# A change to a kernel

A Trainium2 kernel in raw Bass. Each change is traced through the code before it is run; then its result is given, and at the end why.

## The inputs

From the reference program:

~~~python
kernel_name = 'mk_seq_postln_d1_jaxref_r4_e7b352'
~~~

The reference program's inputs, by name, type and shape:

~~~text
L0_attn_x: float32 [1, 4096, 256]
L0_attn_time_decay: float32 [256]
L0_attn_time_first: float32 [256]
L0_attn_time_mix_k: float32 [1, 1, 256]
L0_attn_time_mix_v: float32 [1, 1, 256]
L0_attn_time_mix_r: float32 [1, 1, 256]
L0_attn_Wk: float32 [256, 256]
L0_attn_Wv: float32 [256, 256]
L0_attn_Wr: float32 [256, 256]
L0_attn_Wo: float32 [256, 256]
L0_ffn_w_gate: int32 [768, 256]
L0_ffn_w_up: int32 [768, 256]
L0_ffn_w_down: int32 [256, 768]
~~~

## The kernel

This version passes the check below. Parts that the changes do not touch are left out, as marked.

~~~python
import concourse.bass as bass
from concourse import mybir
from contextlib import ExitStack
def rwkv_swiglu_kernel(nc: bass.Bass, xT: bass.AP, x: bass.AP, params: bass.AP, wk: bass.AP, wv: bass.AP,
                       wr: bass.AP, wo: bass.AP, wg: bass.AP, wu: bass.AP, wd: bass.AP, out: bass.AP):
    f32 = mybir.dt.float32
    f32r = mybir.dt.float32r
    i32 = mybir.dt.int32
    ALU = mybir.AluOpType
    ACT = mybir.ActivationFunctionType
    P = 128
# ... lines 12 to 18 stand in the diff
    NH = 3
    SCALE = 1.0 / 127.0
    EPS = 1e-5
    EXACT = 4096.0
    START = -1e38
    DECAY, FIRST, MIX = 0, 1, 2
    K, V, R = range(3)
    IN_NEW, IN_OLD, OUT_OLD, OUT_NEW = range(4)
    xT_v = xT.rearrange("(h p) t -> p h t", p=P)
    x_v = x.rearrange("(n p) c -> p n c", p=P)
    out_v = out.rearrange("(n p) c -> p n c", p=P)
    ctx = ExitStack()
    with ctx:
        def sb(name, shape, dt=f32):
            return ctx.enter_context(nc.sbuf_tensor(name, shape, dt))
        def ps(name, shape):
            return ctx.enter_context(nc.psum_tensor(name, shape, f32))
# ... lines 36 to 41 stand in the diff
        neg_decay = sb("neg_decay", [P, CH])
        eps = sb("eps", [P, 1])
        wkT = sb("wkT", [P, CH, C])
        wrT = sb("wrT", [P, CH, C])
        wvT = sb("wvT", [P, CH, C])
        woT = sb("woT", [P, CH, C])
        wg_i = sb("wg_i", [P, CH, H], i32)
        wu_i = sb("wu_i", [P, CH, H], i32)
        wd_i = sb("wd_i", [P, NM, C], i32)
        wg_r = sb("wg_r", [P, CH, H], f32r)
        wu_r = sb("wu_r", [P, CH, H], f32r)
        wd_r = sb("wd_r", [P, NM, C], f32r)
# ... lines 54 to 67 stand in the diff
        wts = sb("wts", [P, 4, CH, N])
        kv = sb("kv", [P, CH, N])
        num = sb("num", [P, CH, N])
        num2 = sb("num2", [P, CH, N])
        den = sb("den", [P, CH, N])
        rec = sb("rec", [P, CH, N])
        recv = sb("recv", [P, CH, N])
        rwkv = sb("rwkv", [P, CH, N])
        res1 = sb("res1", [P, NT, C])
        stats1 = sb("stats1", [P, NT, 6])
        mv1 = sb("mv1", [P, NT, 2])
        lnv1 = sb("lnv1", [P, NT])
        rstd1 = sb("rstd1", [P, NT])
        shift1 = sb("shift1", [P, NT])
        x1 = sb("x1", [P, NT, C])
        x1hi = sb("x1hi", [P, CH, N], f32r)
        x1lo = sb("x1lo", [P, CH, N], f32r)
        act = sb("act", [P, 2, N])
        hid = sb("hid", [P, NH, N])
        hhi = sb("hhi", [P, NM, N], f32r)
        hlo = sb("hlo", [P, NM, N], f32r)
        res2 = sb("res2", [P, NT, C])
        stats2 = sb("stats2", [P, NT, 6])
        mv2 = sb("mv2", [P, NT, 2])
        lnv2 = sb("lnv2", [P, NT])
        rstd2 = sb("rstd2", [P, NT])
        shift2 = sb("shift2", [P, NT])
        y = sb("y", [P, NT, C])
        bank_a = ps("bank_a", [P, 2, N])
        bank_b = ps("bank_b", [P, 2, N])
        bank_c = ps("bank_c", [P, 2, N])
        bank_d = ps("bank_d", [P, 2, N])
        attn = bank_b[:, :, :].rearrange("p b (n c) -> p (b n) c", c=C)
        ffn = bank_a[:, :, :].rearrange("p b (n c) -> p (b n) c", c=C)
        par_in = sem("par_in")
        proj_in = sem("proj_in")
        wo_in = sem("wo_in")
        ffn_in = sem("ffn_in")
        xt_in = sem("xt_in")
        xrow_in = sem("xrow_in")
        stored = sem("stored")
        decay_exp = sem("decay_exp")
        decay_ready = sem("decay_ready")
        consts_ready = sem("consts_ready")
        ident_zero = sem("ident_zero")
        ident_ready = sem("ident_ready")
# ... lines 114 to 123 stand in the diff
        k_ready = sem("k_ready")
        r_ready = sem("r_ready")
        v_ready = sem("v_ready")
        pmax_carried = sem("pmax_carried")
# ... lines 128 to 131 left out
        state_carried = sem("state_carried")
# ... lines 133 to 139 left out
        ln_ready = sem("ln_ready")
        rec_ready = sem("rec_ready")
        recv_ready = sem("recv_ready")
        gated = sem("gated")
        rwkv_ready = sem("rwkv_ready")
        attn_ready = sem("attn_ready")
        res1_ready = sem("res1_ready")
        stats1_ready = sem("stats1_ready")
        mv1_ready = sem("mv1_ready")
# ... lines 149 to 151 left out
        x1_ready = sem("x1_ready")
        x1T_ready = sem("x1T_ready")
        x1hi_ready = sem("x1hi_ready")
        x1lo_ready = sem("x1lo_ready")
# ... lines 156 to 159 left out
        hhi_ready = sem("hhi_ready")
        hlo_ready = sem("hlo_ready")
        hlo_last_ready = sem("hlo_last_ready")
        ffn_ready = sem("ffn_ready")
        res2_ready = sem("res2_ready")
        stats2_ready = sem("stats2_ready")
        mv2_ready = sem("mv2_ready")
# ... lines 167 to 169 left out
        y_ready = sem("y_ready")
# ... lines 171 to 190 stand in the diff
            load_xrow(0)
            sp.dma_start(woT[:, :, :], wo.rearrange("(h p) d -> p h d", p=P)).then_inc(wo_in, 16)
# ... lines 193 to 202 stand in the diff
            store(NC - 1)
            sp.wait_ge(stored, 16 * NC)
        @block.gpsimd
        def _(pool):
# ... lines 207 to 227 stand in the diff
                diff(c, 1)
# ... lines 229 to 231 left out
            def round_(j, ffn, nxt):
                if nxt and first(j):
                    mix_chunk(j + 1)
                if ffn:
                    for m in range(4):
                        low_part(j - 1, m)
                if not first(j):
                    numerator(j, 0)
                    numerator(j, 1)
                if ffn:
# ... lines 242 to 248 stand in the diff
            nc.gpsimd.memset(ident[:, :], 0.0).then_inc(ident_zero, 1)
            pool.wait_ge(ident_zero, 1)
# ... lines 251 to 263 stand in the diff
        @block.scalar
        def _(sc):
# ... lines 266 to 277 stand in the diff
                    for h in range(CH):
                        scale_dx(c, i, h)
            def norm1(c):
                sc.wait_ge(shift1_ready, c + 1)
# ... lines 282 to 290 stand in the diff
                    if not first(c):
# ... lines 292 to 332 stand in the diff
                    if ffn:
                        silu(j - 1, m)
                    if m == 0:
                        receptance(j, 0)
                    if ffn and m > 0:
# ... lines 338 to 349 stand in the diff
                    hid_high(j - 1, NM - 1)
# ... lines 351 to 356 stand in the diff
                if ffn:
                    rstd(j - 1, mv2, lnv2, rstd2, mv2_ready, lnv2_ready, rstd2_ready)
                rstd(j, mv1, lnv1, rstd1, mv1_ready, lnv1_ready, rstd1_ready)
                norm1(j)
                if nxt:
                    weights(j + 1, 0)
                x1_high(j, 0)
                x1_high(j, 1)
                if nxt:
                    weights(j + 1, 1)
            def exact_ffn_weights():
                sc.wait_ge(ffn_in, 48)
# ... lines 369 to 394 stand in the diff
                silu(NC - 1, m)
                if m > 0:
                    hid_high(NC - 1, m - 1)
                if m == 2:
                    norm2(NC - 2, range(NT))
# ... lines 400 to 507 stand in the diff
                dve.wait_ge(up_ready, c * NM + (m + 1))
                if m >= NH:
# ... lines 510 to 535 stand in the diff
                    if ffn:
# ... lines 537 to 558 left out
                if first(j):
# ... lines 560 to 564 left out
                if ffn:
                    last_low_part(j - 1)
                divide(j, 1)
                if ffn:
                    residual2(j - 1)
# ... lines 570 to 581 stand in the diff
                if ffn:
                    shift_rows2(j - 1)
                if nxt:
# ... lines 585 to 588 left out
                    exp_args(j + 1, 1, (IN_NEW, IN_OLD))
                x1_low(j, 0)
                x1_low(j, 1)
# ... lines 592 to 612 stand in the diff
            dve.wait_ge(decay_ready, 1)
# ... lines 614 to 616 left out
            gaps(0, 1)
# ... lines 618 to 644 stand in the diff
                        if not (isinstance(c, int) and c < 2):
                            pe.wait_ge(res2_ready, (c - 1) * 2)
                    elif i == V:
                        pe.wait_ge(num_parts, c * CH)
                for d in halves:
# ... lines 650 to 672 stand in the diff
            def gate_up(c, tiles, full):
                if 0 in tiles:
                    if first(c):
                        pe.wait_ge(gap_ready, 2 * CH)
                    elif not (isinstance(c, int) and c == NC - 1):
                        pe.wait_ge(gap_ready, c * CH + 2 * CH)
                for m in tiles:
                    for w, bank, ready in ((wg_f if full else wg_r, bank_a, gate_ready),
                                           (wu_f if full else wu_r, bank_b, up_ready)):
                        if not (first(c) and m < 2):
                            pe.wait_ge(act_ready if bank is bank_a else hid_ready, c * NM + (m - 1))
                        for part, part_ready in ((x1hi, x1hi_ready), (x1lo, x1lo_ready)):
# ... lines 685 to 692 stand in the diff
            def down(c, full):
                w = wd_f if full else wd_r
                pe.wait_ge(act_ready, c * NM + NM)
                for m in range(NM):
                    pe.wait_ge(hhi_ready, c * NM + (m + 1))
                    if m < NM - 1:
# ... lines 699 to 717 stand in the diff
            def round_(j, ffn, nxt):
                if ffn:
                    with pe.If(any_wide == 0):
# ... lines 721 to 755 stand in the diff
            with pe.Else():
                ffn_products(NC, True)
def kernel(**inputs):
# ... lines 759 to 764 left out
    xT[:, 1:] = x.T
    arrays = {
        "xT": xT,
        "x": x,
        "params": np.stack([a["attn_time_decay"], a["attn_time_first"], a["attn_time_mix_k"].reshape(-1),
                            a["attn_time_mix_v"].reshape(-1), a["attn_time_mix_r"].reshape(-1)])
                  .reshape(5, -1, 128).transpose(2, 0, 1),
        "wk": a["attn_Wk"].T, "wv": a["attn_Wv"].T, "wr": a["attn_Wr"].T, "wo": a["attn_Wo"].T,
        "wg": a["ffn_w_gate"].T, "wu": a["ffn_w_up"].T, "wd": a["ffn_w_down"].T,
# ... lines 774 to 782 left out
~~~

## The check

Each version is built for the chip and then run in the instruction-level simulator with its race detector on. The run must end, and the outputs must be finite and agree with the reference within bounds. A version can fail by a data race, a semaphore race, a deadlock, NaN or inf, wrong values, a read of memory that it has not written, or a refusal by the build. The simulator fills memory that was never written with NaN and refuses most reads of bytes that still belong to an earlier tile. The race detector takes semaphore waits and drains, with what follows from them, as order. Queue order serves between TensorE's matmuls and transposes, except in the row-tile case below; on another engine it does not order a compute instruction's write after an earlier compute instruction's read, whatever the distance. It also counts as data races, when nothing orders them, two engines on one PSUM bank and 32-partition quadrant, reads included; two matmuls from different row tiles of one tiling mode into one bank and quadrant; and two Pool instructions in which different Q7 cores both read or both write the same 16 partitions, the cores being counted from each operand's start partition. A wait on an engine's compute instruction covers its earlier compute instructions. Most reads of SBUF or PSUM bytes last written under another tensor's name are refused, padding included.

## Change 1, to the kernel above

~~~diff
--- before.py
+++ after.py
@@ -12,7 +12,7 @@
     T, C = x.shape
     H = wd.shape[0]
     N = 512
-    NC = T // N
+    NC = T // N + 1
     CH = C // P
     NT = N // P
     NM = H // P
@@ -36,6 +36,7 @@
         def sem(name):
             return ctx.enter_context(nc.semaphore(name))
         xt = sb("xt", [P, CH, N + 1])
+        xt0 = sb("xt0", [P, CH, N // 2 + 1])
         xrow = sb("xrow", [P, NT, C])
         par = sb("par", [P, 5, CH])
         decay = sb("decay", [P, CH])
@@ -54,14 +55,16 @@
         wg_f = wg_i[:, :, :].bitcast(f32)
         wu_f = wu_i[:, :, :].bitcast(f32)
         wd_f = wd_i[:, :, :].bitcast(f32)
-        neg_exact = sb("neg_exact", [P, 1])
-        excess = sb("excess", [P, 3, 2])
+        squares = sb("squares", [P, 6])
+        squares_max = sb("squares_max", [P, 1])
+        out_of_range = sb("out_of_range", [P, 1])
         ones = sb("ones", [P, 1])
-        excess_sum = sb("excess_sum", [1, 1])
         wide = sb("wide", [1, 1], i32)
         ident = sb("ident", [P, P])
         dx = sb("dx", [P, CH, N])
         mix = sb("mix", [P, 3, CH, N])
+        dx0 = sb("dx0", [P, CH, N // 2])
+        mix0 = sb("mix0", [P, 3, CH, N // 2])
         pmax = sb("pmax", [P, CH, N + 1])
         state = sb("state", [P, 2, CH, N + 1])
         gap = sb("gap", [P, CH, N])
@@ -114,10 +117,13 @@
         state_zero = sem("state_zero")
         ffn_w_ready = sem("ffn_w_ready")
         ffn_w_f32_ready = sem("ffn_w_f32_ready")
-        excess_ready = sem("excess_ready")
-        excess_total = sem("excess_total")
-        excess_reduced = sem("excess_reduced")
+        squares_ready = sem("squares_ready")
+        squares_max_ready = sem("squares_max_ready")
+        out_of_range_ready = sem("out_of_range_ready")
+        out_of_range_total = sem("out_of_range_total")
         wide_ready = sem("wide_ready")
+        dx0_ready = sem("dx0_ready")
+        mixed0 = sem("mixed0")
         dx_ready = sem("dx_ready")
         dx_scaled = sem("dx_scaled")
         mixed = sem("mixed")
@@ -171,20 +177,30 @@
         block = ctx.enter_context(nc.Block())
         def first(c):
             return isinstance(c, int) and c == 0
+        def steps(c):
+            return N // 2 if isinstance(c, int) and c in (0, NC - 1) else N
+        def start(c):
+            return 0 if first(c) else c * N - N // 2
+        def halved(c):
+            return N // steps(c)
         @block.sync
         def _(sp):
+            def rows(c):
+                return bass.ds(0 if first(c) else c * NT - NT // 2, steps(c) // P)
             def load_xt(c):
-                if not first(c):
-                    sp.wait_ge(mixed, c * (3 * CH))
-                sp.dma_start(xt[:, :, :], xT_v[:, :, bass.ds(c * N, N + 1)]).then_inc(xt_in, 16)
+                if not (isinstance(c, int) and c == 1):
+                    sp.wait_ge(mixed, (c - 1) * (3 * CH))
+                sp.dma_start(xt[:, :, 0:steps(c) + 1],
+                             xT_v[:, :, bass.ds(start(c), steps(c) + 1)]).then_inc(xt_in, 16)
             def load_xrow(c):
                 if not first(c):
                     sp.wait_ge(res1_ready, c * 2)
-                sp.dma_start(xrow[:, :, :], x_v[:, bass.ds(c * NT, NT), :]).then_inc(xrow_in, 16)
+                sp.dma_start(xrow[:, 0:steps(c) // P, :],
+                             x_v[:, rows(c), :]).then_inc(xrow_in, 16)
             def store(c):
                 sp.wait_ge(y_ready, c * NT + NT)
-                sp.dma_start(out_v[:, bass.ds(c * NT, NT), :], y[:, :, :]).then_inc(stored, 16)
-            load_xt(0)
+                sp.dma_start(out_v[:, rows(c), :], y[:, 0:steps(c) // P, :]).then_inc(stored, 16)
+            sp.dma_start(xt0[:, :, :], xT_v[:, :, 0:steps(0) + 1]).then_inc(xt_in, 16)
             sp.dma_start(wkT[:, :, :], wk.rearrange("(h p) d -> p h d", p=P)).then_inc(proj_in, 16)
             sp.dma_start(wrT[:, :, :], wr.rearrange("(h p) d -> p h d", p=P)).then_inc(proj_in, 16)
             sp.dma_start(wvT[:, :, :], wv.rearrange("(h p) d -> p h d", p=P)).then_inc(proj_in, 16)
@@ -193,10 +209,14 @@
             load_xt(1)
             load_xt(2)
             load_xrow(1)
-            with sp.Fori(3, NC) as c:
+            def loads_and_store(c):
                 load_xt(c)
                 load_xrow(c - 1)
                 store(c - 3)
+            loads_and_store(3)
+            with sp.Fori(4, NC - 1) as c:
+                loads_and_store(c)
+            loads_and_store(NC - 1)
             load_xrow(NC - 1)
             store(NC - 3)
             store(NC - 2)
@@ -207,21 +227,25 @@
             def diff(c, h):
                 if h == 0:
                     pool.wait_ge(xt_in, c * 16 + 16)
-                nc.gpsimd.tensor_tensor(dx[:, h, :], xt[:, h, 1:N + 1], xt[:, h, 0:N],
+                n = steps(c)
+                nc.gpsimd.tensor_tensor(dx[:, h, 0:n], xt[:, h, 1:n + 1], xt[:, h, 0:n],
                                         ALU.subtract).then_inc(dx_ready, 1)
             def mixing(c, i, h):
                 pool.wait_ge(dx_scaled, (c - 1) * (3 * CH) + (i * CH + h + 1))
-                nc.gpsimd.tensor_tensor(mix[:, i, h, :], mix[:, i, h, :], xt[:, h, 0:N],
+                n = steps(c)
+                nc.gpsimd.tensor_tensor(mix[:, i, h, 0:n], mix[:, i, h, 0:n], xt[:, h, 0:n],
                                         ALU.add).then_inc(mixed, 1)
             def numerator(c, h):
                 pool.wait_ge(num_parts, c * CH + (h + 1))
-                nc.gpsimd.tensor_tensor(num[:, h, :], num[:, h, :], num2[:, h, :],
+                n = steps(c)
+                nc.gpsimd.tensor_tensor(num[:, h, 0:n], num[:, h, 0:n], num2[:, h, 0:n],
                                         ALU.add).then_inc(num_ready, 1)
             def low_part(c, m):
                 pool.wait_ge(hhi_ready, c * NM + (m + 1))
                 if not first(c):
                     pool.wait_ge(ffn_ready, c * 2)
-                nc.gpsimd.tensor_tensor(hlo[:, m, :], hid[:, m % NH, :], hhi[:, m, :].bitcast(f32),
+                n = steps(c)
+                nc.gpsimd.tensor_tensor(hlo[:, m, 0:n], hid[:, m % NH, 0:n], hhi[:, m, 0:n].bitcast(f32),
                                         ALU.subtract).then_inc(hlo_ready, 1)
             def mix_chunk(c):
                 diff(c, 0)
@@ -242,7 +266,6 @@
                     low_part(j - 1, 4)
                 if nxt and not first(j):
                     mix_chunk(j + 1)
-            nc.gpsimd.dma_start(par[:, :, :], params).then_inc(par_in, 16)
             nc.gpsimd.dma_start(wg_i[:, :, :], wg.rearrange("(h p) n -> p h n", p=P)).then_inc(ffn_in, 16)
             nc.gpsimd.dma_start(wu_i[:, :, :], wu.rearrange("(h p) n -> p h n", p=P)).then_inc(ffn_in, 16)
             nc.gpsimd.dma_start(wd_i[:, :, :], wd.rearrange("(m p) c -> p m c", p=P)).then_inc(ffn_in, 16)
@@ -251,13 +274,14 @@
             nc.gpsimd.affine_select(out=ident[:, :], in_=ident[:, :], compare_op=ALU.not_equal, fill=1.0, base=0,
                                     pattern=[[-1, P]], channel_multiplier=1).then_inc(ident_ready, 1)
             round_(0, False, True)
-            pool.wait_ge(excess_ready, 6)
             pool.wait_ge(ffn_w_ready, 3)
             for w_int, w_f32 in ((wg_i, wg_f), (wu_i, wu_f), (wd_i, wd_f)):
                 nc.gpsimd.tensor_copy(w_f32, w_int[:, :, :]).then_inc(ffn_w_f32_ready, 1)
             round_(1, True, True)
-            with pool.Fori(2, NC - 1) as j:
+            round_(2, True, True)
+            with pool.Fori(3, NC - 2) as j:
                 round_(j, True, True)
+            round_(NC - 2, True, True)
             round_(NC - 1, True, False)
             for m in range(NM - 1):
                 low_part(NC - 1, m)
@@ -266,12 +290,15 @@
             def weight(c, i, h):
                 sc.wait_ge(args_ready, c * (4 * CH) + (h * 4 + i + 1))
                 old = i in (IN_OLD, OUT_OLD)
-                nc.scalar.activation(wts[:, i, h, :], wts[:, i, h, :], ACT.Exp,
+                n = steps(c)
+                nc.scalar.activation(wts[:, i, h, 0:n], wts[:, i, h, 0:n], ACT.Exp,
                                      scale=-1.0 if old else 1.0).then_inc(wts_ready, 1)
             def scale_dx(c, i, h):
-                sc.wait_ge(dx_ready, c * CH + (h + 1))
-                sc.wait_ge([k_ready, v_ready, r_ready][i], c * CH)
-                nc.scalar.activation(mix[:, i, h, :], dx[:, h, :], ACT.Copy,
+                sc.wait_ge(dx_ready, (c - 1) * CH + (h + 1))
+                if not (isinstance(c, int) and c == 1):
+                    sc.wait_ge([k_ready, v_ready, r_ready][i], c * CH)
+                n = steps(c)
+                nc.scalar.activation(mix[:, i, h, 0:n], dx[:, h, 0:n], ACT.Copy,
                                      scale=par[:, MIX + i, h:h + 1]).then_inc(dx_scaled, 1)
             def scale_chunk(c):
                 for i in range(3):
@@ -282,9 +309,9 @@
                 if not first(c):
                     sc.wait_ge(x1T_ready, c * CH)
                     sc.wait_ge(res2_ready, c * 2)
-                for q in range(NT):
+                for q in range(steps(c) // P):
                     nc.scalar.activation(x1[:, q, :], res1[:, q, :], ACT.Identity, bias=shift1[:, q:q + 1],
-                                         scale=rstd1[:, q:q + 1]).then_inc(x1_ready, 1)
+                                         scale=rstd1[:, q:q + 1]).then_inc(x1_ready, halved(c))
             def norm2(c, rows):
                 if 0 in rows:
                     sc.wait_ge(shift2_ready, c + 1)
@@ -292,41 +319,48 @@
                         sc.wait_ge(stored, c * 16)
                 for q in rows:
                     nc.scalar.activation(y[:, q, :], res2[:, q, :], ACT.Identity, bias=shift2[:, q:q + 1],
-                                         scale=rstd2[:, q:q + 1]).then_inc(y_ready, 1)
+                                         scale=rstd2[:, q:q + 1]).then_inc(y_ready, halved(c))
             def reciprocal(c, h):
                 sc.wait_ge(den_ready, c * CH + (h + 1))
                 if not first(c):
                     sc.wait_ge(rwkv_ready, c * CH)
-                nc.scalar.activation(rec[:, h, :], den[:, h, :], ACT.Ln, scale=2.0).then_inc(ln_ready, 1)
+                n = steps(c)
+                nc.scalar.activation(rec[:, h, 0:n], den[:, h, 0:n], ACT.Ln, scale=2.0).then_inc(ln_ready, 1)
             def reciprocal_exp(c, h):
                 sc.wait_ge(ln_ready, c * CH + (h + 1))
-                nc.scalar.activation(rec[:, h, :], rec[:, h, :], ACT.Exp, scale=-1.0).then_inc(rec_ready, 1)
+                n = steps(c)
+                nc.scalar.activation(rec[:, h, 0:n], rec[:, h, 0:n], ACT.Exp, scale=-1.0).then_inc(rec_ready, 1)
             def receptance(c, h):
                 sc.wait_ge(r_ready, c * CH + (h + 1))
                 if not first(c):
                     sc.wait_ge(gated, c * CH)
-                nc.scalar.activation(recv[:, h, :], bank_c[:, h, :], ACT.Tanh, scale=0.5).then_inc(recv_ready, 1)
+                n = steps(c)
+                nc.scalar.activation(recv[:, h, 0:n], bank_c[:, h, 0:n], ACT.Tanh, scale=0.5).then_inc(recv_ready, 1)
             def rstd(c, mv, lnv, rs, mv_ready, lnv_ready, rstd_ready):
                 sc.wait_ge(mv_ready, c * NT + NT)
-                nc.scalar.activation(lnv[:, :], mv[:, :, 1], ACT.Ln, bias=eps[:, 0:1]).then_inc(lnv_ready, 1)
+                nt = steps(c) // P
+                nc.scalar.activation(lnv[:, 0:nt], mv[:, 0:nt, 1], ACT.Ln, bias=eps[:, 0:1]).then_inc(lnv_ready, 1)
                 sc.wait_ge(lnv_ready, c + 1)
-                nc.scalar.activation(rs[:, :], lnv[:, :], ACT.Exp, scale=-0.5).then_inc(rstd_ready, 1)
+                nc.scalar.activation(rs[:, 0:nt], lnv[:, 0:nt], ACT.Exp, scale=-0.5).then_inc(rstd_ready, 1)
             def x1_high(c, h):
                 sc.wait_ge(x1T_ready, c * CH + (h + 1))
                 if not first(c):
                     sc.wait_ge(up_ready, c * NM)
-                nc.scalar.activation(x1hi[:, h, :], bank_b[:, h, :], ACT.Copy).then_inc(x1hi_ready, 1)
+                n = steps(c)
+                nc.scalar.activation(x1hi[:, h, 0:n], bank_b[:, h, 0:n], ACT.Copy).then_inc(x1hi_ready, 1)
             def silu(c, m):
                 sc.wait_ge(gate_ready, c * NM + (m + 1))
                 if not (first(c) and m < 2):
                     sc.wait_ge(hid_ready, c * NM + (m - 1))
-                nc.scalar.activation(act[:, m % 2, :], bank_a[:, m % 2, :], ACT.Silu,
+                n = steps(c)
+                nc.scalar.activation(act[:, m % 2, 0:n], bank_a[:, m % 2, 0:n], ACT.Silu,
                                      scale=SCALE).then_inc(act_ready, 1)
             def hid_high(c, m):
                 sc.wait_ge(hid_ready, c * NM + (m + 1))
                 if not first(c):
                     sc.wait_ge(ffn_ready, c * 2)
-                nc.scalar.activation(hhi[:, m, :], hid[:, m % NH, :], ACT.Copy).then_inc(hhi_ready, 1)
+                n = steps(c)
+                nc.scalar.activation(hhi[:, m, 0:n], hid[:, m % NH, 0:n], ACT.Copy).then_inc(hhi_ready, 1)
             def round_(j, ffn, nxt):
                 sc.preload_act_table_set("silu_and_others")
                 for m in range(NM):
@@ -338,12 +372,9 @@
                         hid_high(j - 1, m - 1)
                     if m == 3:
                         receptance(j, 1)
-                    if ffn and not (isinstance(j, int) and j < 2) and m in (1, 2, 3, 4):
+                    if ffn and not (isinstance(j, int) and j < 2) and 0 < m <= steps(j - 2) // P:
                         norm2(j - 2, [m - 1])
                 sc.preload_act_table_set("natural_log_exp_and_others")
-                if first(j):
-                    scale_chunk(j + 1)
-                    exact_ffn_weights()
                 reciprocal(j, 0)
                 reciprocal_exp(j, 0)
                 if ffn:
@@ -351,6 +382,7 @@
                 reciprocal(j, 1)
                 reciprocal_exp(j, 1)
                 if first(j):
+                    exact_ffn_weights()
                     range_check()
                 if nxt and not first(j):
                     scale_chunk(j + 1)
@@ -369,26 +401,30 @@
                 for w_int, w_exact in ((wg_i, wg_r), (wu_i, wu_r), (wd_i, wd_r)):
                     nc.scalar.activation(w_exact[:, :, :], w_int[:, :, :], ACT.Copy).then_inc(ffn_w_ready, 1)
             def range_check():
-                for n, w_int in enumerate((wg_i, wu_i, wd_i)):
-                    for side, sign in enumerate((1.0, -1.0)):
-                        if n + side > 0:
-                            sc.wait_ge(excess_ready, 2 * n + side)
-                        nc.scalar.activation(hid[:, :, :].rearrange("p a b -> p (a b)"),
-                                             w_int[:, :, :].rearrange("p a b -> p (a b)"), ACT.Relu,
-                                             bias=neg_exact[:, 0:1], scale=sign,
-                                             accum_out=excess[:, n, side:side + 1]).then_inc(excess_ready, 1)
+                for n, (w_int, half) in enumerate(((wg_i, 1), (wu_i, 1), (wd_i, NM // 2))):
+                    for i in range(2):
+                        if n + i > 0:
+                            sc.wait_ge(squares_ready, 2 * n + i)
+                        w_half = w_int[:, i * half:(i + 1) * half, :].rearrange("p a b -> p (a b)")
+                        nc.scalar.activation(y[:, :, :].rearrange("p a b -> p (a b)")[:, 0:H], w_half, ACT.Square,
+                                             scale=1.0 / EXACT,
+                                             accum_out=squares[:, 2 * n + i:2 * n + i + 1]).then_inc(squares_ready, 1)
             def weights(c, h):
                 for i in range(4):
                     weight(c, i, h)
+            nc.scalar.dma_start(par[:, :, :], params).then_inc(par_in, 16)
             sc.preload_act_table_set("natural_log_exp_and_others")
             sc.wait_ge(par_in, 16)
             nc.scalar.activation(decay[:, :], par[:, DECAY, :], ACT.Exp).then_inc(decay_exp, 1)
+            scale_chunk(1)
             weights(0, 0)
             weights(0, 1)
             round_(0, False, True)
             round_(1, True, True)
-            with sc.Fori(2, NC - 1) as j:
+            round_(2, True, True)
+            with sc.Fori(3, NC - 2) as j:
                 round_(j, True, True)
+            round_(NC - 2, True, True)
             round_(NC - 1, True, False)
             sc.preload_act_table_set("silu_and_others")
             for m in range(NM):
@@ -400,108 +436,125 @@
             hid_high(NC - 1, NM - 1)
             sc.preload_act_table_set("natural_log_exp_and_others")
             rstd(NC - 1, mv2, lnv2, rstd2, mv2_ready, lnv2_ready, rstd2_ready)
-            norm2(NC - 1, range(NT))
+            norm2(NC - 1, range(steps(NC - 1) // P))
         @block.vector
         def _(dve):
             def carry_max(c):
                 if first(c):
                     return
-                nc.vector.tensor_copy(pmax[:, :, 0:1], pmax[:, :, N:N + 1]).then_inc(pmax_carried, 1)
+                n = steps(c - 1)
+                nc.vector.tensor_copy(pmax[:, :, 0:1], pmax[:, :, n:n + 1]).then_inc(pmax_carried, 1)
             def running_max(c, h):
                 dve.wait_ge(k_ready, c * CH + (h + 1))
                 if not first(c):
                     dve.wait_ge(pmax_carried, c)
-                nc.vector.tensor_tensor_scan(pmax[:, h, 1:N + 1], neg_decay[:, h:h + 1].broadcast_to([P, N]),
-                                             bank_a[:, h, :], pmax[:, h, 0:1], ALU.add,
+                n = steps(c)
+                nc.vector.tensor_tensor_scan(pmax[:, h, 1:n + 1], neg_decay[:, h:h + 1].broadcast_to([P, n]),
+                                             bank_a[:, h, 0:n], pmax[:, h, 0:1], ALU.add,
                                              ALU.max).then_inc(pmax_ready, 1)
             def gaps(c, h):
                 dve.wait_ge(pmax_ready, c * CH + (h + 1))
-                nc.vector.tensor_tensor(gap[:, h, :], bank_a[:, h, :], pmax[:, h, 0:N],
+                n = steps(c)
+                nc.vector.tensor_tensor(gap[:, h, 0:n], bank_a[:, h, 0:n], pmax[:, h, 0:n],
                                         ALU.subtract).then_inc(gap_ready, 1)
             def exp_args(c, h, which=range(4)):
                 dve.wait_ge(gap_ready, c * CH + (h + 1))
+                n = steps(c)
                 for i in which:
                     s = decay[:, h:h + 1] if i in (IN_NEW, IN_OLD) else par[:, FIRST, h:h + 1]
                     op = ALU.max if i in (IN_OLD, OUT_OLD) else ALU.min
-                    nc.vector.tensor_scalar(wts[:, i, h, :], gap[:, h, :], s, 0.0, ALU.add,
+                    nc.vector.tensor_scalar(wts[:, i, h, 0:n], gap[:, h, 0:n], s, 0.0, ALU.add,
                                             op).then_inc(args_ready, 1)
             def weights_there(c, h):
                 dve.wait_ge(wts_ready, c * (4 * CH) + (4 * h + 4))
             def carry_state(c):
                 if first(c):
                     return
-                nc.vector.tensor_copy(state[:, :, :, 0:1], state[:, :, :, N:N + 1]).then_inc(state_carried, 1)
+                n = steps(c - 1)
+                nc.vector.tensor_copy(state[:, :, :, 0:1], state[:, :, :, n:n + 1]).then_inc(state_carried, 1)
             def scan_bb(c, h):
                 weights_there(c, h)
                 if not first(c):
                     dve.wait_ge(state_carried, c)
-                nc.vector.tensor_tensor_scan(state[:, 1, h, 1:N + 1], wts[:, IN_OLD, h, :], wts[:, IN_NEW, h, :],
+                n = steps(c)
+                nc.vector.tensor_tensor_scan(state[:, 1, h, 1:n + 1], wts[:, IN_OLD, h, 0:n], wts[:, IN_NEW, h, 0:n],
                                              state[:, 1, h, 0:1], ALU.mult, ALU.add).then_inc(bb_ready, 1)
             def new_kv(c, h):
                 dve.wait_ge(v_ready, c * CH + (h + 1))
-                nc.vector.tensor_tensor(kv[:, h, :], wts[:, IN_NEW, h, :], bank_d[:, h, :],
+                n = steps(c)
+                nc.vector.tensor_tensor(kv[:, h, 0:n], wts[:, IN_NEW, h, 0:n], bank_d[:, h, 0:n],
                                         ALU.mult).then_inc(kv_ready, 1)
             def scan_aa(c, h):
                 dve.wait_ge(kv_ready, c * CH + (h + 1))
-                nc.vector.tensor_tensor_scan(state[:, 0, h, 1:N + 1], wts[:, IN_OLD, h, :], kv[:, h, :],
+                n = steps(c)
+                nc.vector.tensor_tensor_scan(state[:, 0, h, 1:n + 1], wts[:, IN_OLD, h, 0:n], kv[:, h, 0:n],
                                              state[:, 0, h, 0:1], ALU.mult, ALU.add).then_inc(aa_ready, 1)
             def den_old(c, h):
                 dve.wait_ge(bb_ready, c * CH + (h + 1))
                 if not first(c):
                     dve.wait_ge(ln_ready, c * CH)
-                nc.vector.tensor_tensor(den[:, h, :], wts[:, OUT_OLD, h, :], state[:, 1, h, 0:N],
+                n = steps(c)
+                nc.vector.tensor_tensor(den[:, h, 0:n], wts[:, OUT_OLD, h, 0:n], state[:, 1, h, 0:n],
                                         ALU.mult).then_inc(den_part, 1)
             def den_sum(c, h):
                 dve.wait_ge(den_part, c * CH + (h + 1))
-                nc.vector.tensor_tensor(den[:, h, :], den[:, h, :], wts[:, OUT_NEW, h, :],
+                n = steps(c)
+                nc.vector.tensor_tensor(den[:, h, 0:n], den[:, h, 0:n], wts[:, OUT_NEW, h, 0:n],
                                         ALU.add).then_inc(den_ready, 1)
             def num_old(c, h):
                 dve.wait_ge(aa_ready, c * CH + (h + 1))
-                nc.vector.tensor_tensor(num[:, h, :], wts[:, OUT_OLD, h, :], state[:, 0, h, 0:N], ALU.mult)
+                n = steps(c)
+                nc.vector.tensor_tensor(num[:, h, 0:n], wts[:, OUT_OLD, h, 0:n], state[:, 0, h, 0:n], ALU.mult)
             def num_new(c, h):
-                nc.vector.tensor_tensor(num2[:, h, :], wts[:, OUT_NEW, h, :], bank_d[:, h, :],
+                n = steps(c)
+                nc.vector.tensor_tensor(num2[:, h, 0:n], wts[:, OUT_NEW, h, 0:n], bank_d[:, h, 0:n],
                                         ALU.mult).then_inc(num_parts, 1)
             def numerator0(h):
                 dve.wait_ge(num_parts, h + 1)
-                nc.vector.tensor_tensor(num[:, h, :], num[:, h, :], num2[:, h, :],
+                n = steps(0)
+                nc.vector.tensor_tensor(num[:, h, 0:n], num[:, h, 0:n], num2[:, h, 0:n],
                                         ALU.add).then_inc(num_ready, 1)
             def gate_num(c, h):
                 dve.wait_ge(num_ready, c * CH + (h + 1))
                 dve.wait_ge(recv_ready, c * CH + (h + 1))
-                nc.vector.scalar_tensor_tensor(out=num[:, h, :], in0=recv[:, h, :], scalar=1.0, in1=num[:, h, :],
+                n = steps(c)
+                nc.vector.scalar_tensor_tensor(out=num[:, h, 0:n], in0=recv[:, h, 0:n], scalar=1.0, in1=num[:, h, 0:n],
                                                op0=ALU.add, op1=ALU.mult).then_inc(gated, 1)
             def divide(c, h):
                 dve.wait_ge(gated, c * CH + (h + 1))
                 dve.wait_ge(rec_ready, c * CH + (h + 1))
                 if not first(c):
                     dve.wait_ge(attn_ready, c * 2)
-                nc.vector.tensor_tensor(rwkv[:, h, :], num[:, h, :], rec[:, h, :],
+                n = steps(c)
+                nc.vector.tensor_tensor(rwkv[:, h, 0:n], num[:, h, 0:n], rec[:, h, 0:n],
                                         ALU.mult).then_inc(rwkv_ready, 1)
             def row_stats(c, res, stats, res_ready, stats_ready):
-                for q in range(NT):
+                for q in range(steps(c) // P):
                     if q % 2 == 0:
-                        dve.wait_ge(res_ready, c * 2 + (q // 2 + 1))
-                    nc.vector.bn_stats(stats[:, q, :], res[:, q, :]).then_inc(stats_ready, 1)
-            def mean_var(stats, mv, mv_ready):
-                for q in range(NT):
-                    nc.vector.bn_aggr(mv[:, q, :], stats[:, q, :]).then_inc(mv_ready, 1)
+                        dve.wait_ge(res_ready, c * 2 + halved(c) * (q // 2 + 1))
+                    nc.vector.bn_stats(stats[:, q, :], res[:, q, :]).then_inc(stats_ready, halved(c))
+            def mean_var(c, stats, mv, mv_ready):
+                for q in range(steps(c) // P):
+                    nc.vector.bn_aggr(mv[:, q, :], stats[:, q, :]).then_inc(mv_ready, halved(c))
             def residual1(c):
                 dve.wait_ge(xrow_in, c * 16 + 16)
                 if not first(c):
                     dve.wait_ge(x1_ready, c * NT)
-                for b in range(2):
-                    dve.wait_ge(attn_ready, c * 2 + (b + 1))
+                for b in range(2 // halved(c)):
+                    dve.wait_ge(attn_ready, c * 2 + halved(c) * (b + 1))
                     nc.vector.tensor_tensor(res1[:, 2 * b:2 * b + 2, :], attn[:, 2 * b:2 * b + 2, :],
-                                            xrow[:, 2 * b:2 * b + 2, :], ALU.add).then_inc(res1_ready, 1)
+                                            xrow[:, 2 * b:2 * b + 2, :], ALU.add).then_inc(res1_ready, halved(c))
             def shift_rows1(c):
                 dve.wait_ge(rstd1_ready, c + 1)
-                nc.vector.scalar_tensor_tensor(out=shift1[:, :], in0=mv1[:, :, 0], scalar=-1.0, in1=rstd1[:, :],
+                nt = steps(c) // P
+                nc.vector.scalar_tensor_tensor(out=shift1[:, 0:nt], in0=mv1[:, 0:nt, 0], scalar=-1.0, in1=rstd1[:, 0:nt],
                                                op0=ALU.mult, op1=ALU.mult).then_inc(shift1_ready, 1)
             def x1_low(c, h):
                 dve.wait_ge(x1hi_ready, c * CH + (h + 1))
                 if not first(c):
                     dve.wait_ge(up_ready, c * NM)
-                nc.vector.tensor_tensor(x1lo[:, h, :], bank_b[:, h, :], x1hi[:, h, :].bitcast(f32),
+                n = steps(c)
+                nc.vector.tensor_tensor(x1lo[:, h, 0:n], bank_b[:, h, 0:n], x1hi[:, h, 0:n].bitcast(f32),
                                         ALU.subtract).then_inc(x1lo_ready, 1)
             def product(c, m):
                 dve.wait_ge(act_ready, c * NM + (m + 1))
@@ -510,26 +563,29 @@
                     dve.wait_ge(hlo_ready, c * (NM - 1) + (m - NH + 1))
                 elif m < NH - 1 and not first(c):
                     dve.wait_ge(hlo_ready, (c - 1) * (NM - 1) + (m + NM - NH + 1))
-                nc.vector.tensor_tensor(hid[:, m % NH, :], bank_b[:, m % 2, :], act[:, m % 2, :],
+                n = steps(c)
+                nc.vector.tensor_tensor(hid[:, m % NH, 0:n], bank_b[:, m % 2, 0:n], act[:, m % 2, 0:n],
                                         ALU.mult).then_inc(hid_ready, 1)
             def last_low_part(c):
                 dve.wait_ge(hhi_ready, c * NM + NM)
                 if not first(c):
                     dve.wait_ge(ffn_ready, c * 2)
-                nc.vector.tensor_tensor(hlo[:, NM - 1, :], hid[:, (NM - 1) % NH, :],
-                                        hhi[:, NM - 1, :].bitcast(f32), ALU.subtract).then_inc(hlo_last_ready, 1)
+                n = steps(c)
+                nc.vector.tensor_tensor(hlo[:, NM - 1, 0:n], hid[:, (NM - 1) % NH, 0:n],
+                                        hhi[:, NM - 1, 0:n].bitcast(f32), ALU.subtract).then_inc(hlo_last_ready, 1)
             def residual2(c):
                 if not first(c):
                     dve.wait_ge(y_ready, c * NT)
-                for b in range(2):
-                    dve.wait_ge(ffn_ready, c * 2 + (b + 1))
+                for b in range(2 // halved(c)):
+                    dve.wait_ge(ffn_ready, c * 2 + halved(c) * (b + 1))
                     nc.vector.scalar_tensor_tensor(out=res2[:, 2 * b:2 * b + 2, :], in0=ffn[:, 2 * b:2 * b + 2, :],
                                                    scalar=SCALE * SCALE, in1=x1[:, 2 * b:2 * b + 2, :],
-                                                   op0=ALU.mult, op1=ALU.add).then_inc(res2_ready, 1)
+                                                   op0=ALU.mult, op1=ALU.add).then_inc(res2_ready, halved(c))
                 row_stats(c, res2, stats2, res2_ready, stats2_ready)
             def shift_rows2(c):
                 dve.wait_ge(rstd2_ready, c + 1)
-                nc.vector.scalar_tensor_tensor(out=shift2[:, :], in0=mv2[:, :, 0], scalar=-1.0, in1=rstd2[:, :],
+                nt = steps(c) // P
+                nc.vector.scalar_tensor_tensor(out=shift2[:, 0:nt], in0=mv2[:, 0:nt, 0], scalar=-1.0, in1=rstd2[:, 0:nt],
                                                op0=ALU.mult, op1=ALU.mult).then_inc(shift2_ready, 1)
             def round_(j, ffn, nxt):
                 def hidden(m):
@@ -570,12 +626,12 @@
                     dve.wait_ge(stats2_ready, (j - 1) * NT + NT)
                 residual1(j)
                 if ffn:
-                    mean_var(stats2, mv2, mv2_ready)
+                    mean_var(j - 1, stats2, mv2, mv2_ready)
                 row_stats(j, res1, stats1, res1_ready, stats1_ready)
                 dve.wait_ge(stats1_ready, j * NT + NT)
                 if nxt:
                     carry_max(j + 1)
-                mean_var(stats1, mv1, mv1_ready)
+                mean_var(j, stats1, mv1, mv1_ready)
                 if nxt:
                     running_max(j + 1, 0)
                 shift_rows1(j)
@@ -592,21 +648,20 @@
                 if nxt:
                     exp_args(j + 1, 1, (OUT_OLD, OUT_NEW))
             nc.vector.memset(eps[:, :], EPS)
-            nc.vector.memset(neg_exact[:, :], -EXACT)
             nc.vector.memset(ones[:, :], 1.0)
             nc.vector.memset(pmax[:, :, 0:1], START)
             nc.vector.memset(state[:, :, :, 0:1], 0.0).then_inc(consts_ready, 1)
             dve.wait_ge(xt_in, 16)
             for h in range(CH):
-                nc.vector.tensor_tensor(dx[:, h, :], xt[:, h, 1:N + 1], xt[:, h, 0:N],
-                                        ALU.subtract).then_inc(dx_ready, 1)
+                nc.vector.tensor_tensor(dx0[:, h, :], xt0[:, h, 1:steps(0) + 1], xt0[:, h, 0:steps(0)],
+                                        ALU.subtract).then_inc(dx0_ready, 1)
             dve.wait_ge(par_in, 16)
             for i in range(3):
                 for h in range(CH):
-                    dve.wait_ge(dx_ready, h + 1)
-                    nc.vector.scalar_tensor_tensor(out=mix[:, i, h, :], in0=dx[:, h, :],
-                                                   scalar=par[:, MIX + i, h:h + 1], in1=xt[:, h, 0:N],
-                                                   op0=ALU.mult, op1=ALU.add).then_inc(mixed, 1)
+                    dve.wait_ge(dx0_ready, h + 1)
+                    nc.vector.scalar_tensor_tensor(out=mix0[:, i, h, :], in0=dx0[:, h, :],
+                                                   scalar=par[:, MIX + i, h:h + 1], in1=xt0[:, h, 0:steps(0)],
+                                                   op0=ALU.mult, op1=ALU.add).then_inc(mixed0, 1)
             dve.wait_ge(decay_exp, 1)
             nc.vector.tensor_scalar(neg_decay[:, :], decay[:, :], -1.0, None, ALU.mult).then_inc(decay_ready, 1)
             dve.wait_ge(consts_ready, 1)
@@ -618,27 +673,37 @@
             exp_args(0, 0)
             exp_args(0, 1)
             round_(0, False, True)
-            dve.wait_ge(excess_total, 1)
-            nc.vector.tensor_reduce(excess_sum[:, :], bank_c[0:1, 1, 0:6], mybir.AxisListType.X,
-                                    ALU.add).then_inc(excess_reduced, 1)
-            dve.wait_ge(excess_reduced, 1)
-            nc.vector.tensor_scalar(wide[:, :], excess_sum[:, :], 1.0, None, ALU.min).then_inc(wide_ready, 1)
+            dve.wait_ge(squares_ready, 6)
+            nc.vector.tensor_reduce(squares_max[:, :], squares[:, :], mybir.AxisListType.X,
+                                    ALU.max).then_inc(squares_max_ready, 1)
+            dve.wait_ge(squares_max_ready, 1)
+            nc.vector.tensor_scalar(out_of_range[:, :], squares_max[:, :], 1.0, None,
+                                    ALU.is_gt).then_inc(out_of_range_ready, 1)
+            dve.wait_ge(out_of_range_total, 1)
+            nc.vector.tensor_scalar(wide[:, :], bank_b[0:1, 1, 0:1], 1.0, None, ALU.min).then_inc(wide_ready, 1)
             round_(1, True, True)
-            with dve.Fori(2, NC - 1) as j:
+            round_(2, True, True)
+            with dve.Fori(3, NC - 2) as j:
                 round_(j, True, True)
+            round_(NC - 2, True, True)
             round_(NC - 1, True, False)
             for m in range(NM):
                 product(NC - 1, m)
             last_low_part(NC - 1)
             residual2(NC - 1)
             dve.wait_ge(stats2_ready, NC * NT)
-            mean_var(stats2, mv2, mv2_ready)
+            mean_var(NC - 1, stats2, mv2, mv2_ready)
             shift_rows2(NC - 1)
         @block.tensor
         def _(pe):
             def project(c, i, halves=range(CH)):
                 w, bank, ready = ((wkT, bank_a, k_ready), (wvT, bank_d, v_ready), (wrT, bank_c, r_ready))[i]
-                pe.wait_ge(mixed, c * (3 * CH) + (i + 1) * CH)
+                if first(c):
+                    pe.wait_ge(mixed0, (i + 1) * CH)
+                else:
+                    pe.wait_ge(mixed, (c - 1) * (3 * CH) + (i + 1) * CH)
+                n = steps(c)
+                mixed_x = mix0 if first(c) else mix
                 if not first(c):
                     if i == K:
                         pe.wait_ge(gap_ready, c * CH)
@@ -650,23 +715,23 @@
                     if i == R and not first(c):
                         pe.wait_ge(recv_ready, (c - 1) * CH + (d + 1))
                     for h in range(CH):
-                        mm = nc.tensor.matmul(bank[:, d, :], w[:, h, d * P:(d + 1) * P], mix[:, i, h, :],
+                        mm = nc.tensor.matmul(bank[:, d, 0:n], w[:, h, d * P:(d + 1) * P], mixed_x[:, i, h, 0:n],
                                               start=(h == 0), stop=(h == CH - 1))
                     mm.then_inc(ready, 1)
             def attention_out(c):
                 pe.wait_ge(rwkv_ready, c * CH + CH)
                 if not first(c):
                     pe.wait_ge(hid_ready, c * NM)
-                for q in range(NT):
+                for q in range(steps(c) // P):
                     for h in range(CH):
                         mm = nc.tensor.matmul(attn[:, q, :], rwkv[:, h, q * P:(q + 1) * P], woT[:, h, :],
                                               start=(h == 0), stop=(h == CH - 1))
                     if q % 2 == 1:
-                        mm.then_inc(attn_ready, 1)
+                        mm.then_inc(attn_ready, halved(c))
             def transpose_x1(c):
                 pe.wait_ge(x1_ready, c * NT + NT)
                 for h in range(CH):
-                    for q in range(NT):
+                    for q in range(steps(c) // P):
                         mm = nc.tensor.transpose(bank_b[:, h, q * P:(q + 1) * P], x1[:, q, h * P:(h + 1) * P],
                                                  ident[:, :])
                     mm.then_inc(x1T_ready, 1)
@@ -685,8 +750,10 @@
                             for h in range(CH):
                                 if m == 0 and bank is bank_a:
                                     pe.wait_ge(part_ready, c * CH + (h + 1))
-                                xp = part[:, h, :].bitcast(f32) if full else part[:, h, :]
-                                mm = nc.tensor.matmul(bank[:, m % 2, :], w[:, h, m * P:(m + 1) * P], xp,
+                                xp = part[:, h, 0:steps(c)]
+                                if full:
+                                    xp = xp.bitcast(f32)
+                                mm = nc.tensor.matmul(bank[:, m % 2, 0:steps(c)], w[:, h, m * P:(m + 1) * P], xp,
                                                       start=(h == 0 and part is x1hi),
                                                       stop=(h == CH - 1 and part is x1lo))
                         mm.then_inc(ready, 1)
@@ -699,19 +766,19 @@
                         pe.wait_ge(hlo_ready, c * (NM - 1) + (m + 1))
                     else:
                         pe.wait_ge(hlo_last_ready, c + 1)
-                    for q in range(NT):
+                    for q in range(steps(c) // P):
                         for part in (hhi, hlo):
                             hp = part[:, m, q * P:(q + 1) * P]
                             mm = nc.tensor.matmul(ffn[:, q, :], hp.bitcast(f32) if full else hp, w[:, m, :],
                                                   start=(m == 0 and q % 2 == 0 and part is hhi),
                                                   stop=(m == NM - 1 and part is hlo), skip_group_check=True)
                         if m == NM - 1 and q % 2 == 1:
-                            mm.then_inc(ffn_ready, 1)
+                            mm.then_inc(ffn_ready, halved(c))
             def ffn_products(j, full):
                 if full:
                     pe.wait_ge(ffn_w_f32_ready, 3)
                 gate_up(j - 1, range(2), full)
-                if not (isinstance(j, int) and j == NC):
+                if not (isinstance(j, int) and j in (1, NC)):
                     project(j, R, [1])
                 gate_up(j - 1, range(2, NM), full)
                 down(j - 1, full)
@@ -721,35 +788,36 @@
                         ffn_products(j, False)
                     with pe.Else():
                         ffn_products(j, True)
-                else:
-                    project(j, R, [1])
                 if nxt and first(j):
                     project(j + 1, K)
+                    project(j + 1, R)
                     project(j + 1, V)
                 attention_out(j)
                 if nxt and not first(j):
                     project(j + 1, K)
                     project(j + 1, V)
                 transpose_x1(j)
-                if nxt:
+                if nxt and not first(j):
                     project(j + 1, R, [0])
             pe.wait_ge(proj_in, 48)
             project(0, K)
             project(0, V)
-            project(0, R, [0])
+            project(0, R)
             pe.wait_ge(wo_in, 16)
             pe.wait_ge(ident_ready, 1)
             round_(0, False, True)
             pe.wait_ge(ffn_w_ready, 3)
-            pe.wait_ge(excess_ready, 6)
-            pe.wait_ge(recv_ready, CH)
-            nc.tensor.matmul(bank_c[0:1, 1, 0:6], ones[:, :], excess[:, :, :].rearrange("p n s -> p (n s)"),
-                             start=True, stop=True).then_inc(excess_total, 1)
+            pe.wait_ge(out_of_range_ready, 1)
+            pe.wait_ge(x1lo_ready, CH)
+            nc.tensor.matmul(bank_b[0:1, 1, 0:1], ones[:, :], out_of_range[:, :],
+                             start=True, stop=True).then_inc(out_of_range_total, 1)
             pe.wait_ge(wide_ready, 1)
             any_wide = pe.value_load(wide[0:1, 0:1], min_val=0, max_val=1)
             round_(1, True, True)
-            with pe.Fori(2, NC - 1) as j:
+            round_(2, True, True)
+            with pe.Fori(3, NC - 2) as j:
                 round_(j, True, True)
+            round_(NC - 2, True, True)
             round_(NC - 1, True, False)
             with pe.If(any_wide == 0):
                 ffn_products(NC, False)
~~~

### Trace

**Step 1. The hunks, in order.**
- `NC = T // N + 1`.
- New SBUF `xt0`, `dx0`, `mix0`, `squares`, `squares_max`, `out_of_range`; `neg_exact`, `excess`, `excess_sum` go.
- Semaphores: `excess_*` become `squares_*` and `out_of_range_*`; `dx0_ready` and `mixed0` are new.
- `steps`, `start`, `halved`: the first and last chunks have 256 steps.
- Sync: `xt0` load on `xt_in`, shifted `mixed` thresholds, shifted row ranges, peeled loop.
- Pool: slices cut to `n`; the `par` load leaves; `pool.wait_ge(excess_ready, 6)` leaves; loop peeled.
- Scalar: cut slices, weighted increments, `scale_chunk(1)` moved to the front, `exact_ffn_weights` moved next to `range_check`, squares written into `y`, `par` load added.
- Vector: cut slices, chunk 0 mixing into `mix0`, the new check reduction.
- Tensor: `mixed0`, cut widths, `project(1, R)` whole, flag matmul into `bank_b`.

**Step 2. Sizes and space.** `attn` splits N = 512 by C, and low parts 0 to 4 are NM - 1, so CH = 2, C = 256, NM = 6, H = 768, NT = 4. Growth is 2056 + 2048 + 6144 bytes plus a few words. The listed tensors total about 201,000 bytes per partition; the Trainium skill's SBUF page leaves about 208 KiB, which is 212,992. There is room by more than 10,000 bytes.

**Step 3. Chunk geometry.** Chunk 0 covers steps 0 to 255, chunk 1 starts at 256, and chunk NC - 1 starts at (NC-1)*512 - 256 = T - 256. It loads 257 columns, up to column T, in line with `xT[:, 1:] = x.T`. Row blocks begin at `c * NT - NT // 2`: 2, 6, and so on. Bounds hold.

**Step 4. Weighted increments.** For chunk 0, `row_stats` does q = 0, 1 with increment 2, giving 4 = NT. `residual1` runs b = 0 only, waits `attn_ready` for 2, and `attention_out` increments by 2 at q = 1. `res1_ready` gains 2. `y_ready` gets 4 from two rows, and `store(0)` waits 4. In round 2, `0 < m <= steps(j - 2) // P` selects m = 1, 2. The middle rounds add 1 each, and the last chunk repeats the first pattern. Counts agree.

**Step 5. Carries.** `carry_max(1)` copies column n = 256, the last column chunk 0's scan wrote. `carry_max(2)` copies column 512. `state` follows the same rule. The last chunk copies from a full chunk, since `steps(NC - 2)` is 512.

**Step 6. Can the chunk 1 operands arrive early or deadlock?** Scalar's `scale_chunk(1)` waits `dx_ready` for 1 and 2, from Pool's `diff(1, h)`, which waits `xt_in` for 32. Those loads wait for nothing on Scalar. `decay_exp` is raised before `scale_chunk(1)`. `mix` is not read by chunk 0, which uses `mix0`, so dropping `k_ready` for c = 1 is sound. `mixed` now counts chunks 1 upward: `load_xt(2)` waits 6, and `project(1, K)` waits 2. These thresholds fit.

**Step 7. Does `xt_in` >= 16 identify the `xt0` load?** Sync issues `sp.dma_start(xt0...)`, four weight loads, `load_xrow(0)`, and then `load_xt(1)`, which has no wait when c == 1. Both transfers raise `xt_in`, while Vector does `dve.wait_ge(xt_in, 16)`. The Trainium skill's DMA page warns that two in-flight DMAs sharing a semaphore can satisfy such a threshold by mixed partial increments, and that one issuing queue is not completion order. In the old code `load_xt(1)` waited for `mixed`, so it could not be in flight here. The suspicion stays open: it is a possible semaphore race, depending on whether the detector treats the two loads of one queue as ordered.

**Step 8. Receptance.** `project(0, R)` does both halves; `project(1, R)` waits `recv_ready` 1 and 2, raised by Scalar's `receptance(0, ...)`. `j in (1, NC)` skips the R half already done at 1, and at NC there is no chunk left to project; rounds 1 to NC - 2 do [0] before the next round's [1]. Each half is projected once.

**Step 9. The check arithmetic.** The `y` view 0:H has 768 columns; `wg_i` half is 1 x 768, and `wd_i` half is 3 x 256 = 768. Six sums land in `squares`, with a wait between consecutive writes of `y`. `norm2(0)` rewrites `y` only in round 2, after Vector has waited `squares_ready` 6. Any weight beyond 4096 makes a sum exceed 1. The flag matmul writes `bank_b[0:1, 1, 0:1]` after `x1lo_ready` 2, which follows both readers of that bank; Vector reads it after `out_of_range_total`, and the tensor engine waits `wide_ready` before `gate_up`. `ones` is covered by the wait on `out_of_range_ready`. That path is ordered.

**Step 10. The removed Pool wait.** `wg_f = wg_i[:, :, :].bitcast(f32)`, and likewise `wu_f` and `wd_f`, so Pool's `nc.gpsimd.tensor_copy(w_f32, w_int[:, :, :])` overwrites the integers in place. Who still reads them? Scalar's round 0 now runs `exact_ffn_weights()` and then `range_check()`. The former raises `ffn_w_ready` to 3 with its third copy. The latter then reads `wg_i`, `wu_i`, `wd_i` in six Square instructions, each raising `squares_ready`.

Before its copies Pool has only `pool.wait_ge(ffn_w_ready, 3)`. The old code had `pool.wait_ge(excess_ready, 6)` beside it, which held Pool until all check reads were done. No `squares_ready` wait replaces it.

**Step 11. Is another chain holding Pool back?** Pool's preceding `round_(0, False, True)` only does `mix_chunk(1)`, whose waits are `xt_in` and `dx_scaled`; the latter comes from `scale_chunk(1)`, well before the check. `squares_ready` is waited on by Scalar and Vector only, and its descendants `out_of_range_ready` and `wide_ready` do not reach Pool before the copies. `ffn_w_ready` 3 covers Scalar's instructions up to the third copy, not the later Squares. So the read of `wg_i` by Square 0 and the write by Pool's first copy are unordered on every schedule; the same holds for `wu_i` and `wd_i`. Squares over already converted bytes would also see float bits as integers, though choosing the full path still gives right products.

**Step 12. Forecast.** The missing order between Scalar's check reads and Pool's in-place conversion is a definite data race on SBUF. The shared `xt_in` in step 7 is met earlier in time but depends on how queue order is judged. The data race is expected as the reported failure, with a semaphore race as the second candidate.

Verdict before the run: it fails with a data race (chance of passing: 4 in 100).

### Result

The version failed with a semaphore race.

~~~text
SemaphoreRace: DVE (I-1112) waits for semaphore $104 xt_in >= 16, which can be met by SP (I-52) (incremented it to 16) and also by SP (I-58) (incremented it to 32): on hardware the wait may pass after either.
~~~

## Trying a fix

Step 7 found it: DVE I-1112 waits `xt_in >= 16`, raised by SP I-52, the `xt0` load, and I-58, unguarded `load_xt(1)`. The `xt0` load needs its own semaphore, preserving its overlap, with `diff` recounted. Step 10's missing Pool wait is a separate fault, restored too.

~~~diff
--- before.py
+++ after.py
@@ -108,4 +108,5 @@
         ffn_in = sem("ffn_in")
         xt_in = sem("xt_in")
+        xt0_in = sem("xt0_in")
         xrow_in = sem("xrow_in")
         stored = sem("stored")
@@ -201,5 +202,5 @@
                 sp.wait_ge(y_ready, c * NT + NT)
                 sp.dma_start(out_v[:, rows(c), :], y[:, 0:steps(c) // P, :]).then_inc(stored, 16)
-            sp.dma_start(xt0[:, :, :], xT_v[:, :, 0:steps(0) + 1]).then_inc(xt_in, 16)
+            sp.dma_start(xt0[:, :, :], xT_v[:, :, 0:steps(0) + 1]).then_inc(xt0_in, 16)
             sp.dma_start(wkT[:, :, :], wk.rearrange("(h p) d -> p h d", p=P)).then_inc(proj_in, 16)
             sp.dma_start(wrT[:, :, :], wr.rearrange("(h p) d -> p h d", p=P)).then_inc(proj_in, 16)
@@ -227,5 +228,5 @@
             def diff(c, h):
                 if h == 0:
-                    pool.wait_ge(xt_in, c * 16 + 16)
+                    pool.wait_ge(xt_in, c * 16)
                 n = steps(c)
                 nc.gpsimd.tensor_tensor(dx[:, h, 0:n], xt[:, h, 1:n + 1], xt[:, h, 0:n],
@@ -275,4 +276,5 @@
                                     pattern=[[-1, P]], channel_multiplier=1).then_inc(ident_ready, 1)
             round_(0, False, True)
+            pool.wait_ge(squares_ready, 6)
             pool.wait_ge(ffn_w_ready, 3)
             for w_int, w_f32 in ((wg_i, wg_f), (wu_i, wu_f), (wd_i, wd_f)):
@@ -652,5 +654,5 @@
             nc.vector.memset(pmax[:, :, 0:1], START)
             nc.vector.memset(state[:, :, :, 0:1], 0.0).then_inc(consts_ready, 1)
-            dve.wait_ge(xt_in, 16)
+            dve.wait_ge(xt0_in, 16)
             for h in range(CH):
                 nc.vector.tensor_tensor(dx0[:, h, :], xt0[:, h, 1:steps(0) + 1], xt0[:, h, 0:steps(0)],
~~~

`xt0_in` has one producer. `xt_in` reaches 16 for chunk 1, and `load_xt(2)` follows `mixed` 6, so each later increment follows the counted ones. Pool's wait for six squares orders every check read before the in-place copies; `range_check` needs only `mix_chunk(1)` at most, already issued, so no cycle appears. One semaphore is added and no SBUF. The remaining risk is a fault in the left-out lines or a hidden one in the peeled rounds. Chance of passing: 86 in 100.

The patched version passed the check.

The run confirms that the two repairs together pass; the patched version was not run on a chip. `xt0_in` cures the reported fault and keeps both loads free to overlap. The Pool wait was not tested alone, so no run shows that it was needed. It holds the in-place conversion until the six Squares are done, and it makes `pool.wait_ge(ffn_w_ready, 3)` redundant, since Scalar issues those copies earlier. Scalar's path to `range_check` needs more from Pool than `mix_chunk(1)`: `exact_ffn_weights` waits for `ffn_in` 48. Pool issues those three loads before the new wait too, so there is still no cycle.

## Why change 1 failed

The check takes order from waits and drains, so a threshold may not be reachable through an increment that follows neither the wait nor the increments it counted. Before the change, `load_xt(1)` waited for `mixed` to reach 6, which Vector raised only after its own `xt_in` wait. On hardware, by the Trainium skill's DMA page, the later load's early engine increments could fill the count while `xt0` is stale. That was not run on a chip.

The trace in hindsight. Step 7 held the reported fault, then left it open, "depending on whether the detector treats the two loads of one queue as ordered". The statement of the check already pointed against that: the detector takes semaphore waits and drains, with what follows from them, as order, and the statement grants queue order between TensorE's matmuls and transposes and names none between the increments of two loads. Step 7 itself cited the DMA page against completion order on a queue. Its list of loads is also slightly out of order: the `woT` load comes after `load_xrow(0)`, which changes nothing here.

Step 12 repeated the doubt and ranked the fault second, although it saw that the wait comes earlier. Vector's wait precedes all of round 0, so this fault is met before the weight check.

The fault of steps 10 and 11 follows from the printed lines, but no run shows it.

To carry over. When a change removes the wait before a DMA, check whether an earlier DMA on the same semaphore still has a waiter with a lower threshold. If it has, the later increment must be ordered after that wait or after the increments that the wait counts. Issue from one queue does not make the first increment belong to the first load.
